# Transformer block with soft-capped attention and capacity-limited mixture of experts

A Trainium2 kernel in raw Bass, and a series of changes to it. Each change is traced through the code, then its result is given.

The kernel runs attention over four batches of 512 tokens with 16 heads, then routes every token to six of 64 experts, adds a shared expert and runs the experts. Each engine has its own queue, whose attention part on the four compute engines is written as `period(b, p)` calls for batch `b` and head `p`; the routing work of batch `b - 1` is spread over the periods of batch `b`. Scores are capped with `Tanh` and exponentiated on the activation queue, pool masks them and prepares norms, the vector queue normalises and routes, and the tensor queue multiplies into the PSUM tensor `ps`. Pool scatters routed rows from `pay` into the DRAM buffer `buf_d` by the indices in `sloti`; the sync queue later writes `lrow` into each expert's last row and loads `xg` from there. Counting semaphores with absolute values, many of them from `cnt(b, n)`, order the queues.

## The inputs

The reference program's inputs, by name, type and shape:

~~~text
L0_attn_x: float32 [4, 512, 256]
L0_attn_wq: float32 [2048, 256]
L0_attn_wk: float32 [2048, 256]
L0_attn_wv: float32 [2048, 256]
L0_attn_wo: float32 [256, 2048]
L0_attn_q_norm_w: float32 [128]
L0_attn_k_norm_w: float32 [128]
L0_attn_rope_cos: float32 [256, 64]
L0_attn_rope_sin: float32 [256, 64]
L0_ffn_gate_weight: float32 [64, 256]
L0_ffn_Wg: float32 [64, 176, 256]
L0_ffn_Wu: float32 [64, 176, 256]
L0_ffn_Wd: float32 [64, 256, 176]
L0_ffn_Sg: float32 [352, 256]
L0_ffn_Su: float32 [352, 256]
L0_ffn_Sd: float32 [256, 352]
L0_c: float32 [4, 256]
L0_wmod: float32 [256, 1536]
~~~

## The kernel

This version passes the check below. Parts that the changes do not touch are left out, as marked.

~~~python
from contextlib import ExitStack
import concourse.bass as bass
from concourse import mybir
F32 = mybir.dt.float32
I32 = mybir.dt.int32
U32 = mybir.dt.uint32
F32R = mybir.dt.float32r
ALU = mybir.AluOpType
ACT = mybir.ActivationFunctionType
X = mybir.AxisListType.X
P = 128
B, T, D = 4, 512, 256
TT = T // P
NT = B * TT
NTOK = B * T
KC = D // P
H, DH = 16, 128
CAP = 50.0
E, M = 64, 176
MC = 88
MS = 352
K, NG, GS, TG = 6, 8, 8, 3
C = 96
MSC = [(0, 128), (128, 128), (256, 96)]
OFF = [0, 512, 1024, 896]
PW = 1536
RING = 4
XR = 8
AHEAD = 7
SIDE = 12
STEPS = 58
RW = 322
TOK = D + E
NACC = 2
NACT = 5
SKIP = 8192.0
NOTOK = 4096
SPREAD = {9: (0, 3), 10: (3, 4), 11: (7, 4), 12: (11, 1), 13: (12, 4), 14: (16, 4), 15: (20, 4)}
def build(nc, x, wqkv, wo, qkw, cossin, ct, wmod, gate, sgu, sd, wgu, wd, out):
    with ExitStack() as ctx:
        def sb(name, shape, dt=F32):
            return ctx.enter_context(nc.sbuf_tensor(name, shape, dt))
        def sem(name):
            return ctx.enter_context(nc.semaphore(name))
        ps = ctx.enter_context(nc.psum_tensor("ps", [P, 8, 512], F32))
        h2_d = nc.dram_tensor("h2_rows", (NTOK, D), F32, kind="Internal").ap()
        buf_d = nc.dram_tensor("slot_rows", (E * C, RW), F32, kind="Internal").ap()
        h2t_d = nc.dram_tensor("h2_transposed", (B, P, KC * T), F32, kind="Internal").ap()
        acc_d = [nc.dram_tensor(f"acc{a}", (NTOK, D), F32, kind="Internal").ap() for a in range(NACC)]
        o95_d = nc.dram_tensor("last_rows", (E, D), F32, kind="Internal").ap()
        xs = sb("xs", [P, NT, D])
        rows = sb("rows", [P, B, 4, D])
        modt = sb("modt", [P, 4, B])
        w95 = sb("w95", [P, NT, E])
        ident = sb("ident", [P, P])
        neghalf = sb("neghalf", [P, 8])
        gates = sb("gates", [P, KC, E])
        wgus = sb("wgus", [P, RING, KC, 2 * M])
        wds = sb("wds", [MC, RING, 2, D])
        warena = sb("warena", [P, KC * H * 3 * DH])
# ... lines 61 to 64 left out
        def part(n):
            v = arena2[:, at[0]:at[0] + n]
            at[0] += n
            return v
# ... lines 69 to 116 left out
        slotf = again([TT * K])
        sloti = again([TT * K], I32)
        lastp = again([E])
        rmax = again([E])
# ... lines 121 to 154 left out
        orow = wos[0:C, 0:RING, :]
        accs = [warena[:, a * NT * D:(a + 1) * NT * D].rearrange("p (i d) -> p i d", i=NT) for a in range(NACC)]
        tri = sb("tri", [P, P])
        trir = sb("trir", [P, P], F32R)
# ... lines 159 to 164 left out
        iota96 = sb("iota96", [P, E])
        iotat = sb("iotat", [P, NT], I32)
        iotat1 = sb("iotat1", [P, NT])
        zrow = sb("zrow", [P, D])
        names = """ld_x0 ld_wq0 ld_x ld_c ld_wmod ld_small ld_wqkv ld_wo ld_gate ld_sh consts fills zeros tables
            silu_c scb_rdy modt_ps rows_ps modt_sb rows_sb clamp cb_rdy g_rdy
            wh_rdy wl_rdy h_full h_high stats aggr var_eps rstd_rdy xn_rdy hmod xt_ps ht_rdy h2t_out h2_out logit_ps
            qkv_rdy squared k_copied v_copied ss_rdy r_tmp r_rdy q_scaled qt_ps kt_ps qt_rdy kt_rdy
            s_rdy sum_inv probs pos_w capped expd p_rdy o_rdy den_rdy o_normed ot_ps ot_rdy y_rdy y_added h2s_rdy x2_rdy
            ones_rdy lrow_rdy rt soft rt_exp sel_rdy pos_rdy lastp_rdy lastt_ps slot_rdy tabw tab_free last_in lastp_upd carry pos_used last_gat
            last_out w95_ps w95_sb ld_sh3 ld_sd sg_ps sg_act sa_rdy sdn_ps shr_rdy
            tr1_ps xgt_rdy gu_ps gact_rdy act_rdy tr2_ps actt_rdy dn_ps orow_rdy
# ... lines 177 to 186 left out
        def cnt(b, n):
            return b * H + (n + 1)
        def head(n):
            return n % H if isinstance(n, int) else n
        def some(count):
            return not (isinstance(count, int) and count <= 0)
        def has_before(b):
            return not (isinstance(b, int) and b == 0)
        def is_last(b):
            return isinstance(b, int) and b == B - 1
        def ln1(b):
            return 0 if isinstance(b, int) and b == 0 else 2 * b - 1
        def ln2(b):
            return 2 * B - 1 if is_last(b) else 2 * b + 2
        def vslot(n):
            return n % 4
        SB = 4
        def sbank(b):
            return 6 if is_last(b) else SB
        @block.sync
        def _(sp):
            sp.dma_start(cts[:], ct).then_inc(s["ld_c"], 16)
            xr, nf = x.rearrange("(i p) d -> p i d", p=P), 3
            sp.dma_start(xs[:, 0:TT, :], xr[:, 0:TT, :]).then_inc(s["ld_x0"], 16)
            sp.dma_start(wmods, wmod).then_inc(s["ld_wmod"], 16)
            sp.dma_start(wq[:, :, 0:nf, :], wqkv[:, :, 0:nf, :]).then_inc(s["ld_wq0"], 16)
            sp.dma_start(qkws[:], qkw).then_inc(s["ld_small"], 16)
            sp.dma_start(css[:], cossin).then_inc(s["ld_small"], 16)
            sp.dma_start(wq[:, :, nf:H, :], wqkv[:, :, nf:H, :]).then_inc(s["ld_wqkv"], 16)
            sp.dma_start(xs[:, TT:NT, :], xr[:, TT:NT, :]).then_inc(s["ld_x"], 16)
            sp.dma_start(wos[:], wo).then_inc(s["ld_wo"], 16)
            sp.dma_start(gates[:], gate).then_inc(s["ld_gate"], 16)
            for u in range(RING):
                sp.dma_start(wgus[:, u], wgu[u]).then_inc(w_in[u], 16)
                sp.dma_start(wds[:, u], wd[u]).then_inc(w_in[u], 16)
            sp.wait_ge(s["fills"], 2)
            sp.dma_start(buf_d.rearrange("(a p) c -> p a c", p=P),
                         pay[:, 0, :].unsqueeze(1).to_broadcast([P, E * C // P, RW])).then_inc(s["tables"], 16)
            sp.wait_ge(s["zeros"], 1)
            for a in range(NACC):
                sp.dma_start(acc_d[a].rearrange("(i p) d -> p i d", p=P),
                             zrow[:].unsqueeze(1).to_broadcast([P, NT, D])).then_inc(s["tables"], 16)
            h2_rows = h2_d.rearrange("(b i p) d -> p b i d", b=B, p=P)
            sp.sem_inc(s["tab_free"], 1)
            def batch_out(b):
                sp.wait_ge(s["hmod"], 2 * b + 2)
                sp.dma_start(h2_rows[:, bass.ds(b, 1)].squeeze(1), pay[:, :, 0:D]).then_inc(s["h2_out"], 16)
                sp.wait_ge(s["h2s_rdy"], b + 1)
                sp.dma_start(h2t_d[bass.ds(b, 1)].squeeze(0), h2s.rearrange("p k t -> p (k t)")).then_inc(s["h2t_out"], 16)
            with sp.Fori(0, B - 2) as b:
                batch_out(b)
                sp.wait_ge(s["tabw"], 16 * TT * K * (b + 1))
                sp.sem_inc(s["tab_free"], 1)
            batch_out(B - 2)
            sp.wait_ge(s["wl_rdy"], cnt(B - 1, 7))
            sp.wait_ge(s["h2t_out"], 16 * (B - 1))
            sp.dma_start(sgus, sgu).then_inc(s["ld_sh"], 16)
            sp.dma_start(h2t[:, 0:B - 1].rearrange("p b k t -> p b (k t)"), h2t_d[0:B - 1].rearrange("b p n -> p b n")).then_inc(s["ld_sh"], 16)
            sp.wait_ge(s["y_rdy"], cnt(B - 1, 11))
            sp.dma_start(sds[:, 0:2, :], sd[0:2 * P, :].rearrange("(m p) d -> p m d", p=P)).then_inc(s["ld_sd"], 16)
            sp.dma_start(sds[0:MS - 2 * P, 2, :], sd[2 * P:MS, :]).then_inc(s["ld_sd"], 16)
            sp.wait_ge(s["tabw"], 16 * TT * K * (B - 1))
            sp.sem_inc(s["tab_free"], 1)
            sp.wait_ge(s["hmod"], 2 * B)
            sp.dma_start(h2_rows[:, B - 1], pay[:, :, 0:D]).then_inc(s["h2_out"], 16)
            sp.wait_ge(s["h2s_rdy"], B)
            sp.dma_start(h2t_d[B - 1], h2s.rearrange("p k t -> p (k t)")).then_inc(s["h2t_out"], 16)
            sp.wait_ge(s["h2t_out"], 16 * B)
            sp.dma_start(h2t[:, B - 1].rearrange("p k t -> p (k t)"), h2t_d[B - 1]).then_inc(s["ld_sh3"], 16)
            sp.wait_ge(s["last_gat"], 16)
            sp.wait_ge(s["tables"], 16 * (1 + NACC))
            sp.wait_ge(s["tabw"], 16 * NT * K)
            sp.dma_start(buf_d.rearrange("(e s) c -> e s c", e=E)[:, C - 1, :], lrow[:]).then_inc(s["last_out"], 16)
            sp.wait_ge(s["last_out"], 16)
            for e in range(XR):
                sp.dma_start(xg[0:C, e, :], buf_d[e * C:(e + 1) * C, :]).then_inc(xg_in[e], 16)
            def gate_up(base, u):
                sp.wait_ge(s["gu_ps"], base + (u + 1))
                sp.dma_start(wgus[:, u % RING], wgu[bass.ds(base + (RING + u), 1)].squeeze(0)).then_inc(w_in[u % RING], 16)
            def rows_in(base, u):
                sp.wait_ge(ys[u % NACC], (base + (u - RING + NACC - u % NACC)) * (16 // NACC))
                sp.dma_start(xg[0:C, (u + RING) % XR, :], buf_d[bass.ds((base + (u + RING)) * C, C), :]).then_inc(xg_in[(u + RING) % XR], 16)
            def last_row(base, u):
                sp.wait_ge(s["orow_rdy"], base + (u + 1))
                sp.dma_start(o95_d[bass.ds(base + u, 1)], orow[C - 1:C, u % RING, :]).then_inc(o95s[u % RING], 16)
            def down(base, u):
                sp.wait_ge(s["dn_ps"], base + (u + 1))
                sp.dma_start(wds[:, u % RING], wd[bass.ds(base + (RING + u), 1)].squeeze(0)).then_inc(w_in[u % RING], 16)
            def sp_period(base, u):
                first = isinstance(base, int) and base == 0
                last = isinstance(base, int) and base == E - XR
                if not (last and u >= XR - RING):
                    gate_up(base, u)
                if not (first and u < 2):
                    if not (last and u - 2 >= XR - RING):
                        down(base, u - 2)
                    last_row(base, u - 2)
                if not (first and u < RING) and not (last and u >= XR - RING):
                    rows_in(base, u)
            for u in range(XR):
                sp_period(0, u)
            with sp.Fori(1, E // XR - 1) as r:
                for u in range(XR):
                    sp_period(r * XR, u)
# ... lines 291 to 308 left out
        def _(pool):
            def hold(c):
                pool.tensor_tensor(holdp[:, c:c + 1], neghalf[:, 0:1], neghalf[:, 0:1], ALU.mult)
# ... lines 312 to 327 left out
            pool.iota(iota96[:], pattern=[[C, E]], base=0, channel_multiplier=0, allow_small_or_imprecise_dtypes=True).then_inc(s["consts"], 1)
            pool.iota(iotat[:], pattern=[[P, NT]], base=0, channel_multiplier=1, allow_small_or_imprecise_dtypes=True).then_inc(s["consts"], 1)
            pool.iota(iotat1[:], pattern=[[P, NT]], base=1, channel_multiplier=1, allow_small_or_imprecise_dtypes=True).then_inc(s["consts"], 1)
            def ln_rstd(l):
                pool.wait_ge(s["aggr"], TT * (l + 1))
# ... lines 333 to 342 left out
            def mask(b, n):
                pool.wait_ge(s["expd"], cnt(b, n))
                hold(0 if not isinstance(n, int) or n % 2 else 4)
                d = prob[:].rearrange("p (a c) -> p a c", a=3)[:, :, 0:P]
                pool.affine_select(out=d, in_=d, compare_op=ALU.is_ge, fill=0.0, base=0,
# ... lines 348 to 351 left out
            def table(ks):
                for i, k in ks:
                    pool.indirect_dma_start(buf_d, bass.IndirectOffsetOnAxis(ap=sloti[:, i * K + k:i * K + k + 1], axis=0),
                                            pay[:, i, :], None, bounds_check=E * C - 1, oob_is_err=False).then_inc(s["tabw"], 16)
            ik = [(i, k) for i in range(TT) for k in range(K)]
            def period(b, p):
                static = isinstance(p, int)
                mask(b, p)
                if static and p == 1 and has_before(b):
                    ln_rstd(ln2(b - 1))
                if static and p == H - 4 and not is_last(b):
                    ln_rstd(ln1(b + 1))
                first, many = SPREAD[p] if static and p in SPREAD and has_before(b) else (0, 0)
                if many == 4:
                    table(ik[first:first + 1])
                    first += 1
                if not (is_last(b) and static and p >= H - 2):
                    norms(b, p + 2)
                if many:
                    if p < SIDE:
                        pool.wait_ge(s["slot_rdy"], TT * b if p == SIDE - 1 else TT * (b - 1) + (first + min(many, 3) - 1) // K + 1)
                        hold(1)
                    table(ik[first:first + min(many, 3)])
            ln_rstd(0)
            norms(0, 0)
            norms(0, 1)
            for p in range(2):
                period(0, p)
            with pool.Fori(2, SIDE) as p:
                period(0, p)
            pool.wait_ge(s["tables"], 16 * (1 + NACC))
            for b in range(B - 1):
                for p in range(SIDE, H):
                    period(b, p)
                for p in range(SIDE):
                    period(b + 1, p)
            for p in range(SIDE, H):
                period(B - 1, p)
            ln_rstd(ln2(B - 1))
            for i in range(TT // 2):
                pool.wait_ge(s["slot_rdy"], TT * (B - 1) + i + 1)
                table(ik[i * K:(i + 1) * K])
            pool.wait_ge(s["lastp_rdy"], 1)
            pool.wait_ge(s["h2_out"], 16 * B)
            pool.wait_ge(s["lrow_rdy"], 2)
            pool.indirect_dma_start(lrow[:, 0:D], None, h2_d, bass.IndirectOffsetOnAxis(ap=lidx[:, 0:1], axis=0),
                                    bounds_check=NTOK - 1, oob_is_err=False).then_inc(s["last_gat"], 16)
            for i in range(TT // 2, TT):
                pool.wait_ge(s["slot_rdy"], TT * (B - 1) + i + 1)
                table(ik[i * K:(i + 1) * K])
            for e in range(E):
                pool.wait_ge(xg_in[e % XR], 16 * (e // XR + 1))
                pool.wait_ge(s["orow_rdy"], e + 1)
# ... lines 405 to 410 left out
        def _(a):
# ... lines 412 to 419 left out
            def take(b, n):
                a.wait_ge(s["qkv_rdy"], cnt(b, n))
                if some(cnt(b, n - 1)):
                    a.wait_ge(s["ss_rdy"], cnt(b, n - 1))
                act_(sq, ps[:, 0:TT, 0:2 * DH].rearrange("p i (c d) -> p i c d", c=2), ACT.Square).then_inc(s["squared"], 1)
                act_(kr, ps[:, 0:TT, DH:2 * DH], ACT.Copy).then_inc(s["k_copied"], 1)
                dst = vx[:, bass.ds(vslot(n) * TT * (DH + 1), TT * (DH + 1))].rearrange("p (i d) -> p i d", i=TT)[:, :, 0:DH]
                a.wait_ge(s["ones_rdy"], 1)
                act_(dst, ps[:, 0:TT, 2 * DH:3 * DH], ACT.Copy).then_inc(s["v_copied"], 1)
            def h_high(b):
                if has_before(b):
                    a.wait_ge(s["qkv_rdy"], cnt(b - 1, H - 1))
                a.wait_ge(s["h_full"], KC * (b + 1))
                act_(hth[:], xn[:].rearrange("p i d -> p (i d)").rearrange("p (k t) -> p k t", k=KC), ACT.Copy).then_inc(s["h_high"], 1)
            def weights_high(b, n):
                if some(cnt(b, n - 1)):
                    a.wait_ge(s["qkv_rdy"], cnt(b, n - 1))
                act_(wh[:], wq[:, :, bass.ds(head(n), 1), :].squeeze(2), ACT.Copy).then_inc(s["wh_rdy"], 1)
            def cap(b, n):
                for q, (j, w) in ((1, (0, 512)), (2, (1, 384)), (2, (3, 128)), (3, (2, 256))):
                    a.wait_ge(s["s_rdy"], 3 * cnt(b, n) + (q - 3))
                    act_(prob[:, OFF[j]:OFF[j] + w], sflat[:, OFF[j]:OFF[j] + w], ACT.Tanh,
                         scale=rn[:, bass.ds(head(n), 1), TT + j:TT + j + 1].squeeze(1)).then_inc(s["capped"], 1)
            def exps(b, n):
                a.wait_ge(s["capped"], 4 * cnt(b, n))
                act_(prob[:, 0:1280], prob[:, 0:1280], ACT.Exp, scale=CAP).then_inc(s["expd"], 1)
            def out_t(b, n):
                a.wait_ge(s["ot_ps"], cnt(b, n))
                act_(ot, ps[:, 7, :], ACT.Copy).then_inc(s["ot_rdy"], 1)
            def h2_static(b):
                a.wait_ge(s["xt_ps"], ln2(b) + 1)
                act_(h2s, ps[:, sbank(b):sbank(b) + KC, :], ACT.Copy).then_inc(s["h2s_rdy"], 1)
            def route_exp(b):
                a.wait_ge(s["soft"], b + 1)
                for i in range(TT):
                    ins = act_(lg[:, i, :], ps[:, sbank(b), i * E:(i + 1) * E], ACT.Exp, bias=mx[:, i:i + 1], accum_out=rs[:, i:i + 1])
                ins.then_inc(s["rt_exp"], 1)
            def route_probs(b):
                a.wait_ge(s["sum_inv"], b + 1)
                for i in range(TT):
                    ins = act_(pay[:, i, D:TOK], lg[:, i, :], ACT.Copy, scale=rs[:, i:i + 1])
                ins.then_inc(s["probs"], 1)
            def period(b, p):
                static = isinstance(p, int)
                cap(b, p)
                if some(cnt(b, p - 1)):
                    out_t(b, p - 1)
                exps(b, p)
                if isinstance(p, int) and p == 3 and has_before(b):
                    h2_static(b - 1)
                if isinstance(p, int) and p == 4 and has_before(b):
                    route_exp(b - 1)
                if not (is_last(b) and isinstance(p, int) and p >= H - 2):
                    take(b, p + 2)
                    if static and p == H - 3 and not is_last(b):
                        h_high(b + 1)
                    if not (is_last(b) and static and p == H - 3):
                        weights_high(b, p + 3)
                if static and p == 8 and has_before(b):
                    a.wait_ge(s["h2t_out"], 16 * b)
                if static and p == 5 and has_before(b):
                    route_probs(b - 1)
            a.wait_ge(s["ld_wq0"], 16)
            weights_high(0, 0)
            h_high(0)
            take(0, 0)
            weights_high(0, 1)
            take(0, 1)
            weights_high(0, 2)
            a.wait_ge(s["ld_wqkv"], 16)
            for p in range(2):
                period(0, p)
            with a.Fori(2, SIDE) as p:
                period(0, p)
            for b in range(B - 1):
                for p in range(SIDE, H):
                    period(b, p)
                for p in range(SIDE):
                    period(b + 1, p)
            for p in range(SIDE, H):
                period(B - 1, p)
            def shared_silu(j):
                mw = MSC[j % 3][1]
                a.wait_ge(s["sg_ps"], j + 1)
                if j >= 2:
                    a.wait_ge(s["sa_rdy"], j - 1)
                act_(sg[0:mw, j % 2, :], ps[0:mw, 2 * (j % 2), :], ACT.Silu).then_inc(s["sg_act"], 1)
            shared_silu(0)
            shared_silu(1)
            out_t(B - 1, H - 1)
            shared_silu(2)
            shared_silu(3)
            act_(warm[:], neghalf[:, 0:1], ACT.Exp)
            h2_static(B - 1)
            route_exp(B - 1)
            route_probs(B - 1)
            for j in range(4, 3 * B):
                shared_silu(j)
            def e_xgt(e, base):
                a.wait_ge(s["tr1_ps"], base + e + 1)
                act_(xgt[:, e % 2], ps[:, 0, 0:KC * C].rearrange("p (k c) -> p k c", k=KC), ACT.Copy).then_inc(s["xgt_rdy"], 1)
            def e_silu(e, base):
                a.wait_ge(s["gu_ps"], base + e + 1)
                act_(gact[:, e % 2], ps[0:C, 1 + e % 2, 0:M], ACT.Silu).then_inc(s["gact_rdy"], 1)
# ... lines 524 to 534 left out
            def e_period(e, base):
                if e == 0 and isinstance(base, int):
                    e_xgt(0, 0)
                if not (isinstance(base, int) and base + e + 1 >= E):
                    e_xgt(e + 1, base)
                e_silu(e, base)
                if not (isinstance(base, int) and base + e < 2):
                    e_orow(e - 2, base) if e >= 2 or isinstance(base, int) else e_orow(e - 2 + XR, base - XR)
            for e in range(XR):
                e_period(e, 0)
            with a.Fori(1, E // XR - 1) as r:
                for e in range(XR):
                    e_period(e, r * XR)
# ... lines 548 to 550 left out
            e_orow(E - 1, 0)
        @block.vector
        def _(v):
            tt, ts, cp = nc.vector.tensor_tensor, nc.vector.tensor_scalar, nc.vector.tensor_copy
            def hold(c):
                nc.vector.memset(holdv[:, c:c + 1], 0.0)
            def ln_stats(l, b):
                for i in range(TT):
                    nc.vector.bn_stats(bst[:, i, :], xs[:, bass.ds(b * TT + i, 1), :].squeeze(1)).then_inc(s["stats"], 1)
                v.wait_ge(s["stats"], TT * (l + 1))
                hold(1)
                for i in range(TT):
                    nc.vector.bn_aggr(mv[:, i, :], bst[:, i, :]).then_inc(s["aggr"], 1)
            def ln_norm(l, b):
                v.wait_ge(s["aggr"], TT * (l + 1))
# ... lines 566 to 569 left out
            def h_modulated(b):
                v.wait_ge(s["xt_ps"], ln1(b) + 1)
                for k in range(KC):
                    ts(full[:, k, :], ps[:, (SB if has_before(b) else 0) + k, :], modt[:, 2 + k, bass.ds(b, 1)], modt[:, k, bass.ds(b, 1)], ALU.mult, ALU.add).then_inc(s["h_full"], 1)
            full = xn[:].rearrange("p i d -> p (i d)").rearrange("p (k t) -> p k t", k=KC)
            def h_low(b):
                v.wait_ge(s["h_full"], KC * (b + 1))
                v.wait_ge(s["h_high"], b + 1)
                tt(htl[:], full, hth[:].bitcast(F32), ALU.subtract).then_inc(s["ht_rdy"], KC)
            def weights_low(b, n):
                v.wait_ge(s["wh_rdy"], cnt(b, n))
                tt(wl[:], wq[:, :, bass.ds(head(n), 1), :].squeeze(2), wh[:].bitcast(F32), ALU.subtract).then_inc(s["wl_rdy"], 1)
# ... lines 582 to 608 left out
            def rows_out(b):
                v.wait_ge(s["rows_ps"], b + 1)
                bk = 4 + 2 * (b % 2)
                cp(rows[:, b], ps[:, bk:bk + 2, :].rearrange("p a (u d) -> p (a u) d", d=D)).then_inc(s["rows_sb"], 1)
            def squares_sum(b, n):
                v.wait_ge(s["squared"], cnt(b, n))
                if some(cnt(b, n - 1)):
                    v.wait_ge(s["r_rdy"], cnt(b, n - 1))
                nc.vector.tensor_reduce(ss[:].rearrange("p (c i) -> p i c", c=2), sq, X, ALU.add).then_inc(s["ss_rdy"], 1)
            def q_scale(b, n):
                v.wait_ge(s["r_rdy"], cnt(b, n))
                v.wait_ge(s["v_copied"], cnt(b, n))
                tt(qn, ps[:, 0:TT, 0:DH], rn[:, bass.ds(head(n), 1), 0:TT].squeeze(1).unsqueeze(2).to_broadcast([P, TT, DH]), ALU.mult).then_inc(s["q_scaled"], 1)
            def qk_t(b, n):
                v.wait_ge(s["qt_ps"], cnt(b, n))
                cp(qt[:], ps[:, 2, :]).then_inc(s["qt_rdy"], 1)
                v.wait_ge(s["kt_ps"], cnt(b, n))
                ts(kt[:], ps[:, 3, :], g[:, bass.ds(head(n), 1)], None, ALU.mult).then_inc(s["kt_rdy"], 1)
# ... lines 627 to 633 left out
            def o_norm(b, n):
                v.wait_ge(s["o_rdy"], cnt(b, n))
                o3 = ps[:, 7, 0:3 * (DH + 1)].rearrange("p (i d) -> p i d", i=3)
                nc.vector.reciprocal(rden[:, 0:3], o3[:, :, DH]).then_inc(s["den_rdy"], 1)
                nc.vector.reciprocal(rden[:, 3:4], ps[:, 6, 256 + DH:257 + DH]).then_inc(s["den_rdy"], 1)
                v.wait_ge(s["den_rdy"], 2 * cnt(b, n))
                tt(on[:, 0:3, :], o3[:, :, 0:DH], rden[:, 0:3].unsqueeze(2).to_broadcast([P, 3, DH]), ALU.mult).then_inc(s["o_normed"], 1)
# ... lines 641 to 648 left out
            def step(b, ins, wait=True):
                rt[0] += 1
                ins.then_inc(s["rt"], 1)
                if wait:
                    v.wait_ge(s["rt"], STEPS * b + rt[0])
            def e3(ap, n):
                return ap.unsqueeze(2).to_broadcast([P, TT, n])
            def max8(b, v8, src, keep):
                hold(2)
                for i in range(TT):
                    step(b, nc.vector.max(v8[:, i, :], src[:, i, :]), i == TT - 1)
                step(b, nc.vector.memset(v8[:, :, keep:8], -1.0))
            def taken(b, c, out, v8, src):
                hold(c)
                for i in range(TT):
                    step(b, nc.vector.match_replace(out[:, i, :], v8[:, i, :], src[:, i, :], -1.0), i == TT - 1)
            def route_soft(b):
                rt[0] = 0
                v.wait_ge(s["logit_ps"], b + 1)
                nc.vector.tensor_reduce(mx, ps[:, sbank(b), 0:TT * E].rearrange("p (i e) -> p i e", i=TT), X, ALU.max, negate=True).then_inc(s["soft"], 1)
            def route_groups(b):
                v.wait_ge(s["rt_exp"], b + 1)
                step(b, nc.vector.tensor_reduce(gsc.rearrange("p i n -> p (i n)"), lg.rearrange("p i (n c) -> p (i n) c", n=NG), X, ALU.max))
                nc.vector.reciprocal(rs, rs).then_inc(s["sum_inv"], 1)
                max8(b, g8, gsc, TG)
                taken(b, 4, gm, g8, gsc)
# ... lines 675 to 677 left out
            def route_experts(b):
                max8(b, w8, tmp, K)
                taken(b, 5, left, w8, tmp)
                ts(selr[:], left, 0.0, None, ALU.is_lt).then_inc(s["sel_rdy"], 1)
# ... lines 682 to 697 left out
            def route_tile(b, i):
                for k in range(K):
                    ins = nc.vector.scalar_tensor_tensor(out=hit[:, k, :], in0=iotae[:], scalar=eif[:, i * K + k:i * K + k + 1], in1=slotm[:, i, :],
                                                         op0=ALU.is_equal, op1=ALU.mult, accum_out=slotf[:, i * K + k:i * K + k + 1])
                    step(b, ins, k == K - 1)
                cp(sloti[:, i * K:(i + 1) * K], slotf[:, i * K:(i + 1) * K]).then_inc(s["slot_rdy"], 1)
            def route_over(b):
                step(b, nc.vector.scalar_tensor_tensor(out=over, in0=over, scalar=1.0 / SKIP, in1=sel, op0=ALU.mult, op1=ALU.mult))
                step(b, tt(w95[:, bass.ds(b * TT, TT), :], over, pay[:, :, D:TOK], ALU.mult))
# ... lines 707 to 714 left out
            def clamp_gate(n, c):
                gate_rows = rows[:, :, c, :]
                ts(sign, gate_rows, 0.0, 2.0, ALU.is_ge, ALU.mult).then_inc(s["clamp"], 1)
                nc.vector.scalar_tensor_tensor(out=gate_rows, in0=gate_rows, scalar=-1.0, in1=gate_rows, op0=ALU.mult, op1=ALU.max).then_inc(s["clamp"], 1)
                v.wait_ge(s["clamp"], 4 * n + 2)
                ts(gate_rows, gate_rows, 0.25, None, ALU.max).then_inc(s["clamp"], 1)
                v.wait_ge(s["clamp"], 4 * n + 3)
                nc.vector.scalar_tensor_tensor(out=gate_rows, in0=sign, scalar=-1.0, in1=gate_rows, op0=ALU.add, op1=ALU.mult).then_inc(s["clamp"], 1)
                v.wait_ge(s["clamp"], 4 * n + 4)
            sign = w95[:].rearrange("p i e -> p (i e)").rearrange("p (b d) -> p b d", b=B)
            def period(b, p):
                if not (is_last(b) and isinstance(p, int) and p == H - 1):
                    qk_t(b, p + 1)
                if not has_before(b) and isinstance(p, int) and p < 2:
                    if p == 0:
                        v.wait_ge(s["rows_sb"], B)
                        ts(rows[:, :, 2, :], rows[:, :, 2, :], 1.0, None, ALU.add).then_inc(s["cb_rdy"], 1)
                    clamp_gate(p, (0, 3)[p])
                if isinstance(p, int) and has_before(b):
                    if p == 1:
                        x_attended(b - 1)
                        ln_stats(ln2(b - 1), b - 1)
                    if p == 2:
                        h2_scaled(b - 1)
                        h2_modulated(b - 1)
                    if p == 4:
                        v.wait_ge(s["h2_out"], 16 * b)
                        v.wait_ge(s["h2s_rdy"], b)
                    if p in route:
                        route[p](b - 1)
                    if 8 <= p < 8 + TT:
                        route_tile(b - 1, p - 8)
                    if p == 9:
                        route_over(b - 1)
                    if p == 10:
                        route_last(b - 1)
                    if p == 7 + TT:
                        assert rt[0] == STEPS, rt[0]
                if isinstance(p, int) and not is_last(b):
                    if p == H - 4:
                        ln_stats(ln1(b + 1), b + 1)
                        ln_norm(ln1(b + 1), b + 1)
                    if p == H - 3:
                        h_modulated(b + 1)
                if not (is_last(b) and isinstance(p, int) and p >= H - 2):
                    squares_sum(b, p + 2)
                if some(cnt(b, p - 1)):
                    y_add(b, p - 1)
                o_norm(b, p)
                if is_last(b) and isinstance(p, int) and p == H - 1:
                    shared_mul(0)
                if not (is_last(b) and isinstance(p, int) and p >= H - 2):
                    q_scale(b, p + 2)
                    if isinstance(p, int) and p == H - 3 and not is_last(b):
                        h_low(b + 1)
                    if not (is_last(b) and isinstance(p, int) and p == H - 3):
                        weights_low(b, p + 3)
            v.wait_ge(s["ld_x0"], 16)
# ... lines 773 to 788 left out
            squares_sum(0, 0)
            q_scale(0, 0)
            weights_low(0, 1)
            rows_out(0)
            rows_out(1)
            qk_t(0, 0)
            squares_sum(0, 1)
            q_scale(0, 1)
            weights_low(0, 2)
            rows_out(2)
            rows_out(3)
            v.wait_ge(s["consts"], 10)
            cp(trir[:], tri[:]).then_inc(s["pos_w"], 1)
            ts(onesr[:], tri[:], 0.0, 1.0, ALU.mult, ALU.add).then_inc(s["pos_w"], 1)
            v.wait_ge(s["ld_x"], 16)
            for p in range(2):
                period(0, p)
            with v.Fori(2, SIDE) as p:
                period(0, p)
            ts(carr[:], iotae[:], 0.0, None, ALU.mult).then_inc(s["carry"], 1)
            nc.vector.memset(lastp, 0.0).then_inc(s["carry"], 1)
            v.wait_ge(s["carry"], 2)
            v.wait_ge(s["cb_rdy"], 1)
            for b in range(B - 1):
                for p in range(SIDE, H):
                    period(b, p)
                for p in range(SIDE):
                    period(b + 1, p)
            for p in range(SIDE, H):
                period(B - 1, p)
            def x_most(b):
                v.wait_ge(s["y_added"], cnt(b, H - 2))
                xb = xs[:, b * TT:(b + 1) * TT, :]
                tt(yacc, yacc, rows[:, b, 0:1, :].to_broadcast([P, TT, D]), ALU.mult).then_inc(s["x2_rdy"], 1)
                v.wait_ge(s["x2_rdy"], 2 * b + 1)
                tt(xb, xb, yacc, ALU.add).then_inc(s["x2_rdy"], 1)
            def x_last(b):
                v.wait_ge(s["y_rdy"], cnt(b, H - 1))
                v.wait_ge(s["x2_rdy"], 2 * b + 2)
                xb = xs[:, b * TT:(b + 1) * TT, :]
                tt(yacc, yps, rows[:, b, 0:1, :].to_broadcast([P, TT, D]), ALU.mult).then_inc(s["y_added"], 1)
                v.wait_ge(s["y_added"], cnt(b, H - 1))
                tt(xb, xb, yacc, ALU.add).then_inc(s["x2_rdy"], 1)
                v.wait_ge(s["x2_rdy"], 2 * b + 3)
                hold(0)
# ... lines 834 to 839 left out
            def shared_res(b):
                v.wait_ge(s["shr_rdy"], 2 * b + 2)
                xb = xs[:, b * TT:(b + 1) * TT, :]
                tt(xb, xb, shr, ALU.add).then_inc(s["x_shared"], 1)
            def shared_add(b):
                shared_half(b, 0)
                shared_half(b, 1)
                shared_res(b)
# ... lines 848 to 872 left out
            v.wait_ge(s["lastt_ps"], 1)
            nc.vector.tensor_reduce(lastf, ps[0:E, 7, 0:P], X, ALU.max).then_inc(s["last_in"], 1)
            v.wait_ge(s["last_in"], 1)
            ts(lastf, lastf, -1.0, 0.0, ALU.add, ALU.max).then_inc(s["last_in"], 1)
# ... lines 877 to 889 left out
            def e_mul(e, base):
                v.wait_ge(s["gact_rdy"], base + e + 1)
                v.wait_ge(s["gu_ps"], base + e + 1)
                tt(act[:, e % 2], ps[0:C, 1 + e % 2, M:2 * M], gact[:, e % 2], ALU.mult).then_inc(s["act_rdy"], 1)
            def e_act_t(e, base):
                v.wait_ge(s["tr2_ps"], base + e + 1)
                cp(actt[:, e % 2], ps[0:MC, 3, 0:2 * C].rearrange("p (m c) -> p m c", m=2)).then_inc(s["actt_rdy"], 1)
            def e_period(e, base):
                e_mul(e, base)
                if not (isinstance(base, int) and base + e < 1):
                    e_act_t(e - 1, base)
# ... lines 901 to 919 left out
        def _(pe):
# ... lines 921 to 933 left out
            def xn_t(src, bank):
                for k in range(KC):
                    for i in range(TT):
                        last = pe.transpose(ps[:, bank + k, i * P:(i + 1) * P], src[:, i, k * P:(k + 1) * P], ident[:])
                last.then_inc(s["xt_ps"], 1)
# ... lines 939 to 976 left out
            def o_t(b, n):
                pe.wait_ge(s["o_normed"], 2 * cnt(b, n))
                for i in range(TT):
                    last = pe.transpose(ps[:, 7, i * P:(i + 1) * P], on[:, i, :], ident[:])
                last.then_inc(s["ot_ps"], 1)
            def proj(b, n):
                pe.wait_ge(s["ot_rdy"], cnt(b, n))
                for i in range(TT):
                    last = mm(yps[:, i, :], ot[:, i * P:(i + 1) * P], wos[:, bass.ds(head(n), 1), :].squeeze(1), start=True, stop=True)
                last.then_inc(s["y_rdy"], 1)
# ... lines 987 to 998 left out
            def h1_t(b):
                pe.wait_ge(s["xn_rdy"], TT * (ln1(b) + 1))
                xn_t(xn, SB if has_before(b) else 0)
            def h2_t(b):
                pe.wait_ge(s["hmod"], 2 * b + 2)
                xn_t(pay, sbank(b))
# ... lines 1005 to 1027 left out
            def period(b, p):
                static = isinstance(p, int)
                scores(b, p)
                if some(cnt(b, p - 1)):
                    o_t(b, p - 1)
                if not (is_last(b) and static and p == H - 1):
                    qk_t(b, p + 1)
                if static and p in (3, 4, 8) and has_before(b) or static and p == H - 3 and not is_last(b):
                    pe.wait_ge(s["capped"], 4 * cnt(b, p))
                    if p == 3:
                        h2_t(b - 1)
                    elif p == 4:
                        router(b - 1)
                    elif p == 8:
                        positions(b - 1)
                    else:
                        h1_t(b + 1)
                if is_last(b) and static and p >= H - 2:
                    if p == H - 2:
                        pe.wait_ge(s["ld_sh"], 32)
                    shared_up(p - (H - 2))
                if not (is_last(b) and static and p >= H - 2):
                    qkv(b, p + 2)
                if static and p == 3 and has_before(b):
                    pe.wait_ge(s["h2s_rdy"], b)
                if static and p == 4 and has_before(b):
                    pe.wait_ge(s["rt_exp"], b)
                if static and p == 8 and has_before(b):
                    pe.wait_ge(s["pos_used"], b)
                if static and p == H - 3 and not is_last(b):
                    pe.wait_ge(s["h_full"], KC * (b + 2))
                if some(cnt(b, p - 1)):
                    pe.wait_ge(s["capped"], 4 * cnt(b, p))
                    proj(b, p - 1)
                pv(b, p)
            h1_t(0)
            qkv(0, 0)
            pe.wait_ge(s["scb_rdy"], KC)
            mod_rows(0)
            mod_rows(1)
            qk_t(0, 0)
            qkv(0, 1)
            pe.wait_ge(s["rows_sb"], 2)
            mod_rows(2)
            mod_rows(3)
            pe.wait_ge(s["rows_sb"], B)
            pe.wait_ge(s["ld_wo"], 16)
            pe.wait_ge(s["ld_gate"], 16)
            for p in range(2):
                period(0, p)
            with pe.Fori(2, SIDE) as p:
                period(0, p)
            for b in range(B - 1):
                for p in range(SIDE, H):
                    period(b, p)
                for p in range(SIDE):
                    period(b + 1, p)
            for p in range(SIDE, H):
                period(B - 1, p)
            o_t(B - 1, H - 1)
            pe.wait_ge(s["y_added"], cnt(B - 1, H - 2))
            proj(B - 1, H - 1)
            def shared_down(b, qs=(0, 1)):
                pe.wait_ge(s["sa_rdy"], b * 3 + 3)
                if b > 0:
                    pe.wait_ge(s["shr_rdy"], 2 * b)
                for q in qs:
                    for i in range(2 * q, 2 * q + 2):
                        for m, (m0, mw) in enumerate(MSC):
                            last = mm(ps[:, 4 + q, (i % 2) * D:(i % 2 + 1) * D], acts[0:mw, (3 * b + m) % NACT, i * P:(i + 1) * P], sds[0:mw, m, :],
                                      start=(m == 0), stop=(m == 2))
                    last.then_inc(s["sdn_ps"], 1)
            shared_up(2)
            shared_up(3)
# ... lines 1102 to 1150 left out
            def down(e, base):
                pe.wait_ge(s["actt_rdy"], base + e + 1)
                if not (isinstance(base, int) and base + e < 2):
                    pe.wait_ge(s["orow_rdy"], base + e - 1)
                for m in range(2):
                    last = mm(ps[0:C, 4 + e % 2, 0:D], actt[:, e % 2, m, :], wds[:, e % RING, m, :], start=(m == 0), stop=(m == 1))
                last.then_inc(s["dn_ps"], 1)
            def period(e, base, r):
                static = isinstance(base, int)
                if not (static and base + e + 1 >= E):
                    tr1(e + 1, base, r + 1 if e + 1 < XR else r + 2)
                gu(e, base, (XR // RING) * r + (e // RING + 1))
                if not (static and base + e < 1):
                    tr2(e + XR - 1, base - XR) if e < 1 else tr2(e - 1, base)
                if not (static and base + e < 2):
                    down(e + XR - 2, base - XR) if e < 2 else down(e - 2, base)
# ... lines 1167 to 1184 left out
def kernel(**inputs):
# ... lines 1186 to 1188 left out
    def a(name):
        return np.asarray(inputs[name])
    def headw(name):
        return a(name).reshape(H, DH, D).transpose(2, 0, 1)
# ... lines 1193 to 1212 left out
    for name, v in arrays.items():
        feed[f"in_{name}"] = c(v)
        args.append(nc.dram_tensor(f"in_{name}", v.shape, F32, kind="ExternalInput").ap())
    args.append(nc.dram_tensor("out_0", (NTOK, D), F32, kind="ExternalOutput").ap())
# ... lines 1217 to 1220 left out
~~~

## The check

Each version is built for the chip and then run in the instruction-level simulator with its race detector on. The run must end, and the outputs must be finite and agree with the reference within bounds. A version can fail by a data race (a PSUM bank conflict among them), a semaphore race, a deadlock, NaN or inf, wrong values, a read of memory that it has not written, or a refusal by the build. The simulator fills memory that was never written with NaN and refuses most reads of bytes that still belong to an earlier tile.

## Change 1, to the kernel above

This one passes the check and is taken as given; a later change starts from it.

~~~diff
--- before.py
+++ after.py
@@ -36,6 +36,8 @@
 SKIP = 8192.0
 NOTOK = 4096
 SPREAD = {9: (0, 3), 10: (3, 4), 11: (7, 4), 12: (11, 1), 13: (12, 4), 14: (16, 4), 15: (20, 4)}
+BLANK = 13
+NOSLOT = 16384
 def build(nc, x, wqkv, wo, qkw, cossin, ct, wmod, gate, sgu, sd, wgu, wd, out):
     with ExitStack() as ctx:
         def sb(name, shape, dt=F32):
@@ -227,6 +229,7 @@
                 sp.dma_start(acc_d[a].rearrange("(i p) d -> p i d", p=P),
                              zrow[:].unsqueeze(1).to_broadcast([P, NT, D])).then_inc(s["tables"], 16)
             h2_rows = h2_d.rearrange("(b i p) d -> p b i d", b=B, p=P)
+            sp.wait_ge(s["tabw"], 16 * BLANK)
             sp.sem_inc(s["tab_free"], 1)
             def batch_out(b):
                 sp.wait_ge(s["hmod"], 2 * b + 2)
@@ -235,7 +238,7 @@
                 sp.dma_start(h2t_d[bass.ds(b, 1)].squeeze(0), h2s.rearrange("p k t -> p (k t)")).then_inc(s["h2t_out"], 16)
             with sp.Fori(0, B - 2) as b:
                 batch_out(b)
-                sp.wait_ge(s["tabw"], 16 * TT * K * (b + 1))
+                sp.wait_ge(s["tabw"], 16 * (TT * K * (b + 1) + BLANK))
                 sp.sem_inc(s["tab_free"], 1)
             batch_out(B - 2)
             sp.wait_ge(s["wl_rdy"], cnt(B - 1, 7))
@@ -245,7 +248,7 @@
             sp.wait_ge(s["y_rdy"], cnt(B - 1, 11))
             sp.dma_start(sds[:, 0:2, :], sd[0:2 * P, :].rearrange("(m p) d -> p m d", p=P)).then_inc(s["ld_sd"], 16)
             sp.dma_start(sds[0:MS - 2 * P, 2, :], sd[2 * P:MS, :]).then_inc(s["ld_sd"], 16)
-            sp.wait_ge(s["tabw"], 16 * TT * K * (B - 1))
+            sp.wait_ge(s["tabw"], 16 * (TT * K * (B - 1) + BLANK))
             sp.sem_inc(s["tab_free"], 1)
             sp.wait_ge(s["hmod"], 2 * B)
             sp.dma_start(h2_rows[:, B - 1], pay[:, :, 0:D]).then_inc(s["h2_out"], 16)
@@ -379,8 +382,9 @@
                 period(0, p)
             with pool.Fori(2, SIDE) as p:
                 period(0, p)
+            pool.wait_ge(s["carry"], 3)
             pool.wait_ge(s["tables"], 16 * (1 + NACC))
-            for b in range(B - 1):
+            with pool.Fori(0, B - 1) as b:
                 for p in range(SIDE, H):
                     period(b, p)
                 for p in range(SIDE):
@@ -491,7 +495,7 @@
                 period(0, p)
             with a.Fori(2, SIDE) as p:
                 period(0, p)
-            for b in range(B - 1):
+            with a.Fori(0, B - 1) as b:
                 for p in range(SIDE, H):
                     period(b, p)
                 for p in range(SIDE):
@@ -807,9 +811,10 @@
                 period(0, p)
             ts(carr[:], iotae[:], 0.0, None, ALU.mult).then_inc(s["carry"], 1)
             nc.vector.memset(lastp, 0.0).then_inc(s["carry"], 1)
-            v.wait_ge(s["carry"], 2)
+            nc.vector.memset(sloti, NOSLOT).then_inc(s["carry"], 1)
+            v.wait_ge(s["carry"], 3)
             v.wait_ge(s["cb_rdy"], 1)
-            for b in range(B - 1):
+            with v.Fori(0, B - 1) as b:
                 for p in range(SIDE, H):
                     period(b, p)
                 for p in range(SIDE):
@@ -1077,7 +1082,7 @@
                 period(0, p)
             with pe.Fori(2, SIDE) as p:
                 period(0, p)
-            for b in range(B - 1):
+            with pe.Fori(0, B - 1) as b:
                 for p in range(SIDE, H):
                     period(b, p)
                 for p in range(SIDE):
~~~

## Change 2, on top of change 1

This one passes the check and is taken as given; a later change starts from it.

~~~diff
--- before.py
+++ after.py
@@ -258,7 +258,7 @@
             sp.dma_start(h2t[:, B - 1].rearrange("p k t -> p (k t)"), h2t_d[B - 1]).then_inc(s["ld_sh3"], 16)
             sp.wait_ge(s["last_gat"], 16)
             sp.wait_ge(s["tables"], 16 * (1 + NACC))
-            sp.wait_ge(s["tabw"], 16 * NT * K)
+            sp.wait_ge(s["tabw"], 16 * (NT * K + BLANK))
             sp.dma_start(buf_d.rearrange("(e s) c -> e s c", e=E)[:, C - 1, :], lrow[:]).then_inc(s["last_out"], 16)
             sp.wait_ge(s["last_out"], 16)
             for e in range(XR):
~~~

## Change 3, to the kernel above

~~~diff
--- before.py
+++ after.py
@@ -491,7 +491,7 @@
                 period(0, p)
             with a.Fori(2, SIDE) as p:
                 period(0, p)
-            for b in range(B - 1):
+            with a.Fori(0, B - 1) as b:
                 for p in range(SIDE, H):
                     period(b, p)
                 for p in range(SIDE):
~~~

The change replaces the Python loop over batches on the activation queue with a runtime `Fori` loop, leaving those on the pool, vector and tensor queues unrolled. Two things are to be checked: whether `has_before`, `is_last` and `sbank` select the same instructions for a runtime `b` as for each integer, and whether the wait counts from `cnt` and the slices through `head` and `vslot` keep their values.

In the loop, `period(b, p)` covers `p` 12 to 15 and `period(b + 1, p)` covers 0 to 11. `has_before` guards the branches at `p` 3, 4, 5 and 8, where the batch is `b + 1`, and a line of `h_high`, called with `b + 1`; integers 1 to 3 give true, and so does a register. `is_last` is tested together with `p` 13 or above, where the batch is 0 to 2 and both forms give false. Batch 3 meets only `p` below 12 inside the loop. `h2_static` and `route_exp` receive 0 to 2, so `sbank` is 4 and `ln2` is `2 * b + 2` in both forms.

`cnt` remains `b * H + (n + 1)` as a register expression. `some` accepts a register, and the integer counts are positive too: the smallest is `cnt(0, 11)` = 12, in `out_t`. `head` and `vslot` receive `p`, `p + 2` or `p + 3`, Python integers up to 18 that do not depend on `b`. The periods 12 to 15 of `B - 1` and `h2_static(B - 1)`, with bank 6, stay outside the loop with integers.

Verdict: it passes the check.

Result: the version passed the check.

## Change 4, on top of change 2

~~~diff
--- before.py
+++ after.py
@@ -1082,7 +1082,7 @@
                 period(0, p)
             with pe.Fori(2, SIDE) as p:
                 period(0, p)
-            with pe.Fori(0, B - 1) as b:
+            for b in range(B - 1):
                 for p in range(SIDE, H):
                     period(b, p)
                 for p in range(SIDE):
~~~

The change returns the tensor queue's loop over batches from a runtime `Fori` loop to an unrolled Python loop, while the other queues keep theirs. Two things are to be checked: whether `has_before` and `is_last` on integer batches leave `period` issuing the same matmuls, transposes and semaphore increments, and whether `sbank` and `h1_t` pick the PSUM banks that the a and v queues read.

The loop body has `p` 12 to 15 with `b` and 0 to 11 with `b + 1`. On pe `has_before` stands beside `p in (3, 4, 8)`, where the batch is 1 to 3, true as integer or register. `is_last` stands beside `p` 13 to 15, where the batch is 0 to 2, false in both forms; `is_last(3)` meets only `p` up to 11. `some(cnt(b, p - 1))` sees at least 12. The same calls are issued. `xt_ps` still rises to 1 with `h1_t(0)`, 2 with `h1_t(1)`, 3 with `h2_t(0)`, and on to 7 with `h2_t(2)`: the values `ln1(b) + 1` and `ln2(b) + 1` that a and v await.

`h2_t(b - 1)` receives 0 to 2, so `sbank` gives 4 for the integer. `h2_static`, `route_exp` and `route_soft` call it with a register and also get 4. `h1_t(b + 1)` takes `SB`, so `xn_t` writes banks 4 and 5, and `h_modulated(b + 1)` on v reads `SB + k`, again 4 and 5. Writer and reader share the banks on every trip.

Verdict: it passes the check.

Result: the version passed the check.

## Change 5, to the kernel above

~~~diff
--- before.py
+++ after.py
@@ -36,6 +36,8 @@
 SKIP = 8192.0
 NOTOK = 4096
 SPREAD = {9: (0, 3), 10: (3, 4), 11: (7, 4), 12: (11, 1), 13: (12, 4), 14: (16, 4), 15: (20, 4)}
+BLANK = 13
+NOSLOT = 16384
 def build(nc, x, wqkv, wo, qkw, cossin, ct, wmod, gate, sgu, sd, wgu, wd, out):
     with ExitStack() as ctx:
         def sb(name, shape, dt=F32):
@@ -255,7 +257,7 @@
             sp.dma_start(h2t[:, B - 1].rearrange("p k t -> p (k t)"), h2t_d[B - 1]).then_inc(s["ld_sh3"], 16)
             sp.wait_ge(s["last_gat"], 16)
             sp.wait_ge(s["tables"], 16 * (1 + NACC))
-            sp.wait_ge(s["tabw"], 16 * NT * K)
+            sp.wait_ge(s["tabw"], 16 * (NT * K + BLANK))
             sp.dma_start(buf_d.rearrange("(e s) c -> e s c", e=E)[:, C - 1, :], lrow[:]).then_inc(s["last_out"], 16)
             sp.wait_ge(s["last_out"], 16)
             for e in range(XR):
~~~

The change defines `BLANK` and `NOSLOT` and raises the sync queue's last `tabw` wait, before `lrow` goes into `buf_d`, by `16 * BLANK`. Two things are to be checked: whether the write of `lrow` comes after every scatter into `buf_d`, and whether the scatters that pool issues bring `tabw` to `16 * (NT * K + BLANK)`.

The write of `lrow` stands behind `sp.wait_ge(s["tabw"], 16 * (NT * K + BLANK))`, that is 16 * 109 = 1744. Each scatter in `table` adds 16. Such a wait puts the write behind every scatter, provided the count gets there.

Pool's loop is still `for b in range(B - 1):`, so `has_before(0)` is false and batch 0's periods issue no scatter. Batches 1 to 3 each issue 3 + 4 + 4 + 1 + 4 + 4 + 4 = 24, together 72. The two closing loops of `table(ik[i * K:(i + 1) * K])` issue 4 * 6 = 24. The total is 96 scatters, and `tabw` stops at 1536, short by 16 * 13 = 208.

Pool then enters `for e in range(E):` and waits for `xg_in[0]` at 16. That increment belongs to sync's first load of `xg`, which follows the `tabw` wait and the `last_out` wait. Sync stands at 1536 of 1744, pool at 0 of 16, and whatever pool holds further on is behind its own wait. Neither queue can move, and `lrow` is not written.

Verdict: it deadlocks.

Result: the version deadlocked.

~~~text
DeadlockException: Deadlock detected!
simulate(): machine quiescent with 17 timeline(s) still parked — deadlock:
  core 0 I-123: parked on SemWait { wait: SyncWait { sync_type: semaphore, id: 176, ant_name: Some("tabw"), wait_mode: sem_ge_imm, wait_value: Some(1744), wait_reg: None }, receive_overhead_ns: 0 }
  core 0 I-1398: parked on SemWait { wait: SyncWait { sync_type: semaphore, id: 208, ant_name: Some("xg_in0"), wait_mode: sem_ge_imm, wait_value: Some(16), wait_reg: None }, receive_overhead_ns: 8 }
  core 0 I-3049: parked on SemWait { wait: SyncWait { sync_type: semaphore, id: 193, ant_name: Some("tr1_ps"), wait_mode: sem_ge_imm, wait_value: Some(1), wait_reg: None }, receive_overhead_ns: 8 }
[cut]
~~~
